# Reordering the VectorE and TensorE instruction order in the quantised feed-forward block, with its helper functions split into smaller steps

A Trainium2 kernel in raw Bass, reviewed for correctness before it was run.

## The reference

~~~python
import numpy as np
import jax
import jax.numpy as jnp
def _softmax(x, axis=-1):
    return jax.nn.softmax(x, axis=axis)
def _gelu(x):
    return jax.nn.gelu(x, approximate=True)
def _silu(x):
    return jax.nn.silu(x)
def _sigmoid(x):
    return jax.nn.sigmoid(x)
def _layernorm(x, axis=-1, eps=1e-05):
    m = jnp.mean(x, axis=axis, keepdims=True)
    v = jnp.var(x, axis=axis, keepdims=True)
    return (x - m) / jnp.sqrt(v + eps)
def _scatter_add(tgt, idx, src, axis=0):
    return tgt.at[idx].add(src)
def _segment_sum(src, seg, n):
    return jax.ops.segment_sum(src, seg, n)
kernel_name = 'mk_perceiver_d1_seqx_r4_3a2d67'
def setup_inputs(seed: int=0):
    np.random.seed(seed)
    _w = jnp.asarray
    def _rec_inputs():
        import jax
        import jax.numpy as jnp
        _rk = jax.random.key(seed)
        x = -0.0002928 + 1 * jax.random.normal(jax.random.fold_in(_rk, 1), (64, 64, 256), jnp.float32)
        _lenS = 64 - jax.random.randint(jax.random.fold_in(_rk, 7), (64,), 0, max(1, 64 // 4) + 1, jnp.int32)
        _lenS2 = 256 - jax.random.randint(jax.random.fold_in(_rk, 8), (64,), 0, max(1, 256 // 4) + 1, jnp.int32)
        _ctx_1024P = jax.random.normal(jax.random.fold_in(_rk, 11), (64, 16, 256), jnp.float32)
        _ctx_1024c = jax.random.dirichlet(jax.random.fold_in(_rk, 511), 0.3 * jnp.ones((16,), jnp.float32), (64, 256))
        _ctx_1024t = jnp.einsum('bsk,bkd->bsd', _ctx_1024c, _ctx_1024P)
        _ctx_1024t = _ctx_1024t * jax.lax.rsqrt(jnp.mean(jnp.square(_ctx_1024t)) + 1e-12) * 0.953939
        ctx_1024 = -1.39393e-06 + 0.999914 * (_ctx_1024t + 0.3 * jax.random.normal(jax.random.fold_in(_rk, 611), (64, 256, 256), jnp.float32))
        return (x, ctx_1024)
    x, ctx_1024 = _rec_inputs()
    def _L0_xattn_setup():
        import jax, jax.numpy as jnp
        import numpy as np
        D_MODEL = 256
        N_HEADS = 16
        D_KEYS = D_MODEL // N_HEADS
        key = jax.random.key(seed)
        ks = jax.random.split(key, 11)
        B, L, S = (2, 512, 512)
        inp = {'queries': jax.random.normal(ks[0], (B, L, D_MODEL), dtype=jnp.float32), 'keys': jax.random.normal(ks[1], (B, S, D_MODEL), dtype=jnp.float32), 'values': jax.random.normal(ks[2], (B, S, D_MODEL), dtype=jnp.float32), 'Wq': jax.random.normal(ks[3], (D_MODEL, D_MODEL), dtype=jnp.float32) / np.sqrt(D_MODEL), 'bq': jax.random.normal(ks[4], (D_MODEL,), dtype=jnp.float32) / np.sqrt(D_MODEL), 'Wk': jax.random.normal(ks[5], (D_MODEL, D_MODEL), dtype=jnp.float32) / np.sqrt(D_MODEL), 'bk': jax.random.normal(ks[6], (D_MODEL,), dtype=jnp.float32) / np.sqrt(D_MODEL), 'Wv': jax.random.normal(ks[7], (D_MODEL, D_MODEL), dtype=jnp.float32) / np.sqrt(D_MODEL), 'bv': jax.random.normal(ks[8], (D_MODEL,), dtype=jnp.float32) / np.sqrt(D_MODEL), 'Wo': jax.random.normal(ks[9], (D_MODEL, D_MODEL), dtype=jnp.float32) / np.sqrt(D_MODEL), 'bo': jax.random.normal(ks[10], (D_MODEL,), dtype=jnp.float32) / np.sqrt(D_MODEL)}
        return inp
    _L0_xattn_all = _L0_xattn_setup()
    _L0_xattn_in = {k: v for k, v in _L0_xattn_all.items() if k in ('Wq', 'bq', 'Wk', 'bk', 'Wv', 'bv', 'Wo', 'bo')}
    del _L0_xattn_all
    def _L0_attn_setup():
        import jax, jax.numpy as jnp
        import numpy as np
        D_MODEL = 256
        N_HEADS = 16
        D_HEAD = D_MODEL // N_HEADS
        key = jax.random.key(seed)
        ks = jax.random.split(key, 5)
        s = 0.02
        return {'x': jax.random.normal(ks[0], (4, 512, D_MODEL), dtype=jnp.float32), 'w_qkv': jax.random.normal(ks[1], (D_MODEL, 3 * D_MODEL), dtype=jnp.float32) * s, 'b_qkv': jnp.zeros((3 * D_MODEL,), dtype=jnp.float32), 'w_out': jax.random.normal(ks[2], (D_MODEL, D_MODEL), dtype=jnp.float32) * s, 'b_out': jnp.zeros((D_MODEL,), dtype=jnp.float32)}
    _L0_attn_all = _L0_attn_setup()
    _L0_attn_in = {k: v for k, v in _L0_attn_all.items() if k in ('w_qkv', 'b_qkv', 'w_out', 'b_out')}
    del _L0_attn_all
    def _L0_ffn_setup():
        import jax, jax.numpy as jnp
        import numpy as np
        HIDDEN = 256
        INNER = 1024
        def _weight_quant(w):
            scale = 1.0 / jnp.clip(jnp.mean(jnp.abs(w)), 1e-05)
            wq = jnp.clip(jnp.round(w * scale), -1.0, 1.0) / scale
            return w + jax.lax.stop_gradient(wq - w)
        def _act_quant(x):
            scale = 127.0 / jnp.clip(jnp.max(jnp.abs(x), axis=-1, keepdims=True), 1e-05)
            xq = jnp.clip(jnp.round(x * scale), -128.0, 127.0) / scale
            return x + jax.lax.stop_gradient(xq - x)
        def _bitlinear(x, w):
            return jnp.einsum('bsi,oi->bso', _act_quant(x), _weight_quant(w))
        key = jax.random.key(seed)
        k0, k1, k2, k3 = jax.random.split(key, 4)
        x = jax.random.normal(k0, (4, 512, HIDDEN), dtype=jnp.float32)
        w_gate = jax.random.normal(k1, (INNER, HIDDEN), dtype=jnp.float32) / np.sqrt(HIDDEN)
        w_up = jax.random.normal(k2, (INNER, HIDDEN), dtype=jnp.float32) / np.sqrt(HIDDEN)
        w_down = jax.random.normal(k3, (HIDDEN, INNER), dtype=jnp.float32) / np.sqrt(INNER)
        return {'x': x, 'w_gate': w_gate, 'w_up': w_up, 'w_down': w_down}
    _L0_ffn_all = _L0_ffn_setup()
    _L0_ffn_in = {k: v for k, v in _L0_ffn_all.items() if k in ('w_gate', 'w_up', 'w_down')}
    del _L0_ffn_all
    return {'x': x, 'ctx_1024': ctx_1024, 'L0_xattn_Wq': _L0_xattn_in['Wq'], 'L0_xattn_bq': _L0_xattn_in['bq'], 'L0_xattn_Wk': _L0_xattn_in['Wk'], 'L0_xattn_bk': _L0_xattn_in['bk'], 'L0_xattn_Wv': _L0_xattn_in['Wv'], 'L0_xattn_bv': _L0_xattn_in['bv'], 'L0_xattn_Wo': _L0_xattn_in['Wo'], 'L0_xattn_bo': _L0_xattn_in['bo'], 'L0_attn_w_qkv': _L0_attn_in['w_qkv'], 'L0_attn_b_qkv': _L0_attn_in['b_qkv'], 'L0_attn_w_out': _L0_attn_in['w_out'], 'L0_attn_b_out': _L0_attn_in['b_out'], 'L0_ffn_w_gate': _L0_ffn_in['w_gate'], 'L0_ffn_w_up': _L0_ffn_in['w_up'], 'L0_ffn_w_down': _L0_ffn_in['w_down']}
def reference(x, ctx_1024, L0_xattn_Wq, L0_xattn_bq, L0_xattn_Wk, L0_xattn_bk, L0_xattn_Wv, L0_xattn_bv, L0_xattn_Wo, L0_xattn_bo, L0_attn_w_qkv, L0_attn_b_qkv, L0_attn_w_out, L0_attn_b_out, L0_ffn_w_gate, L0_ffn_w_up, L0_ffn_w_down):
    import jax
    import jax.numpy as jnp
    def _L0_xattn_ref(queries, keys, values, Wq, bq, Wk, bk, Wv, bv, Wo, bo):
        import jax, jax.numpy as jnp
        import numpy as np
        D_MODEL = 256
        N_HEADS = 16
        D_KEYS = D_MODEL // N_HEADS
        B, L, _ = queries.shape
        S = keys.shape[1]
        H, E = (N_HEADS, D_KEYS)
        scale = E ** (-0.5)
        q = (queries @ Wq.T + bq).reshape(B, L, H, E)
        k = (keys @ Wk.T + bk).reshape(B, S, H, E)
        v = (values @ Wv.T + bv).reshape(B, S, H, E)
        scores = jnp.einsum('blhe,bshe->bhls', q, k)
        attn = jax.nn.softmax(scores * scale, axis=-1)
        out = jnp.einsum('bhls,bshe->blhe', attn, v).reshape(B, L, H * E)
        return out @ Wo.T + bo
    def _L0_attn_ref(x, w_qkv, b_qkv, w_out, b_out):
        import jax, jax.numpy as jnp
        import numpy as np
        D_MODEL = 256
        N_HEADS = 16
        D_HEAD = D_MODEL // N_HEADS
        B, T, C = x.shape
        qkv = x @ w_qkv + b_qkv
        q, k, v = jnp.split(qkv, 3, axis=-1)
        def heads(t):
            return t.reshape(B, T, N_HEADS, D_HEAD).transpose(0, 2, 1, 3)
        q, k, v = (heads(q), heads(k), heads(v))
        att = jnp.einsum('bhqd,bhkd->bhqk', q, k) / jnp.sqrt(jnp.float32(D_HEAD))
        causal = jnp.tril(jnp.ones((T, T), dtype=bool))
        att = jnp.where(causal, att, -jnp.inf)
        att = jax.nn.softmax(att, axis=-1)
        y = jnp.einsum('bhqk,bhkd->bhqd', att, v)
        y = y.transpose(0, 2, 1, 3).reshape(B, T, C)
        return y @ w_out + b_out
    def _L0_ffn_ref(x, w_gate, w_up, w_down):
        import jax, jax.numpy as jnp
        import numpy as np
        HIDDEN = 256
        INNER = 1024
        def _weight_quant(w):
            scale = 1.0 / jnp.clip(jnp.mean(jnp.abs(w)), 1e-05)
            wq = jnp.clip(jnp.round(w * scale), -1.0, 1.0) / scale
            return w + jax.lax.stop_gradient(wq - w)
        def _act_quant(x):
            scale = 127.0 / jnp.clip(jnp.max(jnp.abs(x), axis=-1, keepdims=True), 1e-05)
            xq = jnp.clip(jnp.round(x * scale), -128.0, 127.0) / scale
            return x + jax.lax.stop_gradient(xq - x)
        def _bitlinear(x, w):
            return jnp.einsum('bsi,oi->bso', _act_quant(x), _weight_quant(w))
        gate = jax.nn.silu(_bitlinear(x, w_gate))
        up = _bitlinear(x, w_up)
        return _bitlinear(gate * up, w_down)
    x = x + _L0_xattn_ref(_layernorm(x, axis=-1), ctx_1024, ctx_1024, L0_xattn_Wq, L0_xattn_bq, L0_xattn_Wk, L0_xattn_bk, L0_xattn_Wv, L0_xattn_bv, L0_xattn_Wo, L0_xattn_bo)
    x = x + _L0_attn_ref(_layernorm(x, axis=-1), L0_attn_w_qkv, L0_attn_b_qkv, L0_attn_w_out, L0_attn_b_out)
    x = x + _L0_ffn_ref(_layernorm(x, axis=-1), L0_ffn_w_gate, L0_ffn_w_up, L0_ffn_w_down)
    return x
_drawn_inputs = setup_inputs
def setup_inputs(seed=0):
    import zlib
    import numpy as np
    out = dict(_drawn_inputs(seed))
    spreads = {'L0_attn_b_qkv': (0.0, 0.287), 'L0_attn_b_out': (0.0, 0.1)}
    factors = {'L0_xattn_bq': 4.361, 'L0_xattn_bk': 8.0}
    for name, (base, spread) in spreads.items():
        noise = np.random.default_rng([zlib.crc32(name.encode()), seed]).standard_normal(out[name].shape)
        drawn = base * np.exp(spread * noise) if base else spread * noise
        out[name] = jnp.asarray(drawn.astype(out[name].dtype))
    for name, factor in factors.items():
        out[name] = (out[name] * factor).astype(out[name].dtype)
    return out
~~~

## The kernel before

This version passed the check below.

Parts that the change does not touch are left out, as marked.

~~~python
import concourse.bass as bass
from concourse import mybir
from contextlib import ExitStack
F32 = mybir.dt.float32
BF16 = mybir.dt.bfloat16
F32R = mybir.dt.float32r
ALU = mybir.AluOpType
ACT = mybir.ActivationFunctionType
AX = mybir.AxisListType
P = 128
L = 64
S = 256
D = 256
H = 16
E = D // H
KT = D // P
PAIRS = H // 2
INNER = 1024
IT = INNER // P
EPS = 1e-5
ROUND = 12582912.0
def block_kernel(nc, x, ctx_t, wq, bq, wk, bk, wv, bv, wo, bo, w_qkv, b_qk, b_v2, w_out, b_out,
                 w_gate, w_up, w_down, ident, q_mask, q_mask8, h_mask, causal, out):
    B = x.shape[0]
    NT = B * L // P
# ... lines 26 to 29 left out
    with ctx:
        def sb(name, shape, dt=F32):
            return ctx.enter_context(nc.sbuf_tensor(name, shape, dt))
        def sem(name):
            return ctx.enter_context(nc.semaphore(name))
        psum = ctx.enter_context(nc.psum_tensor("psum", [P, 8, 512], F32))
# ... lines 36 to 183 left out
        def pe_xt(pe, t):
            pe.wait_ge(xn_done, t + 1)
            if not isinstance(t, int) or t > 1:
                pe.wait_ge(y_ev, t - 1)
            for k in range(KT):
# ... lines 189 to 204 left out
                for n, (w, c) in enumerate(((wkh, ch), (wkh, cl), (wkl, ch))):
                    for k in range(KT):
                        last = nc.tensor.matmul(k_ps[:, m, :], w[:, k, cols], c[s][:, k, :],
                                                start=n + k == 0, stop=n == 2 and k == KT - 1)
            last.then_inc(k_mm, 1)
        def pe_v(pe, t, s):
            b = t * 2 + s
            pe.wait_ge(ch_done, b + 1)
            pe.wait_ge(cl_done, b + 1)
            pe.wait_ge(v_ev, b)
            if not isinstance(t, int) or t > 0:
                pe.wait_ge(r_ev, b - 1)
            for kh in range(2):
                keys = slice(kh * P, (kh + 1) * P)
                for n, (c, w) in enumerate(((ch, wvh), (ch, wvl), (cl, wvh))):
                    for k in range(KT):
                        last = nc.tensor.matmul(v_ps[:, kh, :], c[s][:, k, keys], w[:, k, :],
                                                start=n + k == 0, stop=n == 2 and k == KT - 1)
            last.then_inc(v_mm, 1)
        def pe_scores(pe, t, s):
            b = t * 2 + s
            pe.wait_ge(k_ev, b * 4 + 4)
            pe.wait_ge(kl_ev, b * 4 + 4)
            pe.wait_ge(qbd_done, b * 3 + 3)
            for g in range(4):
                m = g // 2
                if not isinstance(b, int) or b > 0:
                    pe.wait_ge((pt_dve, pt_act)[g % 2], b * 2 + m - 1)
                for u in range(2):
                    heads = slice(2 * u, 2 * u + 2)
                    out_s = sp[g][:, u * S:(u + 1) * S]
                    nc.tensor.matmul(out_s, qbh[s][g % 2][:, m, heads, :].rearrange("p a q -> p (a q)"),
                                     kx[g % 2][:, m, :], start=True, stop=False)
                    last = nc.tensor.matmul(
                        out_s, qbl[s][rows(g), m, heads, :].rearrange("p a q -> p (a q)"),
                        kx[g % 2][rows(g), m, :], start=False, stop=True)
                last.then_inc(s_mm, 1)
        def pe_transpose(pe, t, s):
            b = t * 2 + s
            for g in range(4):
                pe.wait_ge(exp_done, b * 8 + 2 * g + 2)
                for u in range(2):
                    for kh in range(2):
                        c = (2 * u + kh) * P
                        last = nc.tensor.transpose(sp[g][:, c:c + P],
                                                   probs[:, 2 * g + u, kh * P:(kh + 1) * P], id_sb[:])
                last.then_inc(t_mm, 1)
        def pe_r(pe, t, s, last_one=False):
            b = t * 2 + s
            pe.wait_ge(rm_done, b + 1)
            if not last_one:
                pe.wait_ge(v_ev, b + 2)
            for m in range(KT):
                last = nc.tensor.transpose(r_ps[:, m, :], rm[:, m, :], id_sb[:])
            last.then_inc(r_mm, 1)
        def pe_pv(pe, t, s):
            b = t * 2 + s
            pe.wait_ge(v_ev, b + 1)
            pe.wait_ge(o_ev, b)
            for m in range(KT):
                pe.wait_ge(pt_dve, b * 2 + m + 1)
                pe.wait_ge(pt_act, b * 2 + m + 1)
                for kh in range(2):
                    for c in range(4):
                        j = 4 * m + c
                        last = nc.tensor.matmul(op[32 * c:32 * c + 32, m * P:(m + 1) * P],
                                                v_sb[s][:, kh, 32 * j:32 * j + 32],
                                                probsT[:, j, kh, :], start=kh == 0, stop=kh == 1)
            last.then_inc(pv_mm, 1)
        def pe_out(pe, t, last_tile):
            pe.wait_ge(o_ev, t * 2 + 2)
            pe.wait_ge(ql_ev, t * 2 + (2 if last_tile else 4))
            for k in range(KT):
                last = nc.tensor.matmul(y_ps, oT[:, k, :], wo_sb[:, k, :],
                                        start=k == 0, stop=k == KT - 1)
            last.then_inc(y_mm, 1)
        def dve_stats(v, t, src, arrived=None):
            if arrived is not None:
                v.wait_ge(arrived[0], arrived[1])
            v.wait_ge(stats_s[0], t * 3)
            v.wait_ge(xn_s[0], t)
            nc.vector.bn_stats(stat[:], src).then_inc(stats_s[0], 1)
            v.drain()
            nc.vector.bn_aggr(mv[:], stat[:]).then_inc(stats_s[0], 1)
            v.wait_ge(stats_s[0], t * 3 + 2)
            v.wait_ge(rstd_s[0], t)
            nc.vector.tensor_scalar(vare[:], mv[:, 1:2], EPS, None, ALU.add).then_inc(stats_s[0], 1)
        stats_s, xn_s, rstd_s = [stats], [xn_done], [rstd_done]
        def dve_xn(v, t, src, free, per_tile=1):
            v.wait_ge(rstd_s[0], t + 1)
            v.wait_ge(free, t * per_tile)
            nc.vector.tensor_scalar(xn[:], src, mv[:, 0:1], rstd[:, 0:1],
                                    ALU.subtract, ALU.mult).then_inc(xn_s[0], 1)
        def dve_v(v, t, s):
            v.wait_ge(v_mm, t * 2 + s + 1)
            nc.vector.tensor_tensor(v_sb[s][:], v_ps, bv_sb[:].unsqueeze(1).to_broadcast([P, 2, D]),
                                    ALU.add).then_inc(v_ev, 1)
        def dve_k(v, t, s):
            b = t * 2 + s
            for hb in range(2):
                v.wait_ge(k_ev, b * 4 + 2 * hb + 2)
                for m in range(KT):
                    nc.vector.scalar_tensor_tensor(
                        kx[hb][half(1 - hb), m, :], k_ps[half(hb), m, :], bk_sb[half(hb), m:m + 1],
                        kx[hb][half(hb), m, :].bitcast(F32), ALU.add,
                        ALU.subtract).then_inc(kl_ev, 1)
        def dve_q(v, t):
            v.wait_ge(qbd_done, t * 6)
            v.wait_ge(q_ev, t * 2 + 2)
            for m in range(KT):
                nc.vector.scalar_tensor_tensor(ql[:, m, :], q_ps[:, m, :], bq_sb[:, m:m + 1],
                                               qh[:, m, :].bitcast(F32), ALU.add,
                                               ALU.subtract).then_inc(ql_ev, 1)
            for hb in range(2):
                for to in range(2):
                    nc.vector.tensor_copy(qd[hb][half(to)], qh[half(hb)].bitcast(F32))\
                      .then_inc(qd_done, 1)
        def dve_pt(v, t, s, groups=(0, 2)):
            b = t * 2 + s
            for g in groups:
                v.wait_ge(t_mm, b * 4 + g + 1)
                nc.vector.tensor_copy(probsT[:, 2 * g:2 * g + 2, :, :].rearrange("p a b c -> p (a b c)"),
                                      sp[g]).then_inc(pt_dve, 1)
        def dve_inverse(v, t, s):
            b = t * 2 + s
            v.wait_ge(exp_done, b * 8 + 8)
            v.wait_ge(rm_done, b)
            nc.vector.reciprocal(rinv[:], rsum[:]).then_inc(inv_done, 1)
        def dve_o(v, t, s):
            b = t * 2 + s
            v.wait_ge(pv_mm, b + 1)
            v.wait_ge(r_ev, b + 1)
            v.wait_ge(o_ev, b)
            nc.vector.tensor_tensor(o_prod[:], o_ps, r_sb[:], ALU.mult).then_inc(op_done, 1)
            v.wait_ge(op_done, b + 1)
            nc.vector.tensor_tensor(oT[:, :, s * L:(s + 1) * L], o_prod[:, :, 0, :],
                                    o_prod[:, :, 1, :], ALU.add).then_inc(o_ev, 1)
        def dve_y(v, t):
            v.wait_ge(y_mm, t + 1)
            v.wait_ge(xb_done, t + 1)
            r = x_all[:, bass.ds(t, 1), :].rearrange("p a d -> p (a d)")
            nc.vector.tensor_tensor(r, y_ps, r, ALU.add).then_inc(y_ev, 1)
        def dve_max(v, t, s):
            b = t * 2 + s
            for g in range(4):
                v.wait_ge(s_mm, b * 4 + g + 1)
                nc.vector.tensor_reduce(nmax[:, 2 * g:2 * g + 2],
                                        sp[g].rearrange("p (u s) -> p u s", u=2), AX.X, ALU.max,
                                        negate=True).then_inc(max_done, 1)
        def act_xt(a, t):
            a.wait_ge(xt_mm, t + 1)
            nc.scalar.activation(xnT[:], xt_ps, ACT.Copy).then_inc(xt_ev, 1)
        def act_q(a, t):
            a.wait_ge(q_mm, t + 1)
            a.wait_ge(qd_done, t * 4)
            a.wait_ge(ql_ev, t * 2)
            for m in range(KT):
                nc.scalar.activation(qh[:, m, :], q_ps[:, m, :], ACT.Identity,
                                     bias=bq_sb[:, m:m + 1]).then_inc(q_ev, 1)
        def act_c(a, t, s):
            a.wait_ge(c_in[s], (t + 1) * 16)
            if not isinstance(t, int) or t > 0:
                a.wait_ge(v_mm, t * 2 + s - 1)
                a.wait_ge(k_mm, t * 2 + s - 1)
# ... lines 369 to 381 left out
        def act_r(a, t, s):
# ... lines 383 to 385 left out
            nc.scalar.activation(r_sb[:].rearrange("p m h q -> p m (h q)"), r_ps,
                                 ACT.Copy).then_inc(r_ev, 1)
        def act_exp(a, t, s, before=None, q_of=None):
            b = t * 2 + s
            a.wait_ge(inv_done, b)
            for g in range(4):
                if g == 2 and q_of is not None:
                    act_q(a, q_of)
                if g == (2 if s == 0 else 3) and before is not None:
                    act_r(a, *before)
                a.wait_ge(max_done, b * 4 + g + 1)
# ... lines 397 to 409 left out
        def pool_qbd(p, t, s):
            if not isinstance(t, int) or t > 0:
                p.wait_ge(s_mm, t * 8 + 4 * s - 4)
            for q, qb, ready, count in ((qd[0], qbh[s][0], qd_done, 2), (qd[1], qbh[s][1], qd_done, 4),
# ... lines 414 to 432 left out
        with nc.Block() as block:
            @block.sync
            def _(sp_):
                sp_.dma_start(x_sb[:], x_v[0]).then_inc(x_in, 16)
                sp_.dma_start(c_sb[0][:], c_v[0, 0]).then_inc(c_in[0], 16)
                for dst, src in SET1:
                    sp_.dma_start(dst, src).then_inc(w1_in, 16)
                sp_.dma_start(c_sb[1][:], c_v[0, 1]).then_inc(c_in[1], 16)
                for dst, src in SET2:
                    sp_.dma_start(dst, src).then_inc(w2_in, 16)
                for dst, src in SET3:
                    sp_.dma_start(dst, src).then_inc(w3_in, 16)
                with sp_.Fori(0, NT - 1) as t:
                    sp_.wait_ge(xn_done, t + 1)
# ... lines 447 to 490 left out
            def _(v):
                nc.vector.memset(minus_half[:], -0.5).then_inc(const_set, 1)
                nc.vector.memset(ones[:], 1.0).then_inc(const_set, 1)
                nc.vector.memset(v2[:], 0.0).then_inc(const_set, 1)
                dve_stats(v, 0, x_sb[:], (x_in, 16))
                dve_xn(v, 0, x_sb[:], xt_mm)
                v.wait_ge(w1_in, 16 * len(SET1))
# ... lines 498 to 506 left out
                def body(t, first, last):
                    if not first:
                        dve_o(v, t - 1, 1)
                    if not last:
                        dve_stats(v, t + 1, x_sb[:], (x_in, (t + 2) * 16))
                    dve_inverse(v, t, 0)
                    if not last:
# ... lines 514 to 538 left out
            def _(a):
# ... lines 540 to 546 left out
                def body(t, last):
# ... lines 548 to 551 left out
                    if not last:
                        act_c(a, t + 1, 0)
                    act_exp(a, t, 1, (t, 0), None if last else t + 1)
                    if not last:
                        act_k(a, t + 1, 0)
# ... lines 557 to 633 left out
        y2_ps = bank[7][:, 0:D]
        at = lambda t: x_all[:, bass.ds(t, 1), :].rearrange("p a d -> p (a d)")
        wb = [wg_b[:].rearrange("p k n -> p (k n)"), wu_b[:].rearrange("p k n -> p (k n)"),
              wd_b[:].rearrange("p k n -> p (k n)")]
# ... lines 638 to 658 left out
        def dve_wternary(v, i):
# ... lines 660 to 663 left out
            for n in range(2):
                half = slice(n * INNER, (n + 1) * INNER)
                nc.vector.tensor_scalar(wb[i][:, half], w_raw[i][:, half], -ROUND, None,
                                        ALU.add).then_inc(wq_step, 1)
        def pe_xt2(pe, t):
# ... lines 669 to 744 left out
        def dve_y2(v, t):
            v.wait_ge(y2_mm, t + 1)
            v.wait_ge(xb2_done, t + 1)
            nc.vector.tensor_tensor(at(t), y2_ps, at(t), ALU.add).then_inc(y2_ev, 1)
        def dve_v2(v, t, par):
            v.wait_ge(v2_mm, t + 1)
            if not isinstance(t, int) or t > 1:
                v.wait_ge(v2_ev, t * 4 - 4)
            nc.vector.tensor_tensor(v2b[par][:], v2_ps, bv2_sb[:], ALU.add).then_inc(v2b_done, 1)
# ... lines 754 to 756 left out
        def act_qk(a, t, par):
            a.wait_ge(qk_mm, t + 1)
            if not isinstance(t, int) or t > 1:
                a.wait_ge(s2_mm, t - 1)
            for m in range(2 * KT):
# ... lines 762 to 791 left out
        def pool_xb2(p, t):
            p.wait_ge(xn2_done, t + 1)
            nc.gpsimd.tensor_tensor(at(t), at(t), bout_sb[:], ALU.add).then_inc(xb2_done, 1)
        with nc.Block() as block:
            @block.tensor
# ... lines 797 to 831 left out
            def _(v):
# ... lines 833 to 836 left out
                for t in range(3):
                    dve_stats(v, t, at(t))
                    dve_xn(v, t, at(t), xt2_mm)
                    if t > 0:
                        dve_v2(v, t - 1, t - 1)
                dve_max2(v, 0)
                dve_sub2(v, 0)
                def body(t, par, first=False, ahead3=True, ahead2=True, ahead1=True,
                         scale=False, ternary=None):
                    if ahead3:
                        dve_stats(v, t + 3, at(t + 3))
                    dve_sum2(v, t)
                    if ahead3:
                        dve_xn(v, t + 3, at(t + 3), xt2_mm)
                    if ahead2:
                        dve_v2(v, t + 2, par)
                    if scale:
                        dve_wscale(v)
                    if ternary is not None:
                        dve_wternary(v, ternary)
                    if ahead1:
# ... lines 858 to 874 left out
            def _(a):
# ... lines 876 to 881 left out
                act_exp2(a, 0)
                def body(t, par, ahead3=True, ahead2=True, ahead1=True, sums=(), rounded=None):
                    if ahead2:
                        act_qk(a, t + 2, par)
                    for i in sums:
                        act_wabs(a, i)
                    if rounded is not None:
                        act_wround(a, rounded)
                    act_pt2(a, t)
                    if ahead3:
                        act_xt2(a, t + 3)
                    if ahead1:
                        act_exp2(a, t + 1)
                        act_v2(a, t + 1, 1 - par)
                body(0, 0, sums=(0, 1))
                body(1, 1, sums=(2,))
                with a.Fori(1, NT // 2 - 2) as n:
                    body(n * 2, 0)
                    body(n * 2 + 1, 1)
                body(NT - 4, 0, rounded=0)
                body(NT - 3, 1, ahead3=False, rounded=1)
                body(NT - 2, 0, ahead3=False, ahead2=False, rounded=2)
                body(NT - 1, 1, ahead3=False, ahead2=False, ahead1=False)
            @block.gpsimd
            def _(p):
                p.wait_ge(w2_in, 16 * len(SET2))
                pool_rstd(p, 0)
                pool_xb2(p, 0)
                pool_rstd(p, 1)
                pool_kbd8(p, 0, 0)
                pool_xb2(p, 1)
                pool_rstd(p, 2)
                pool_kbd8(p, 1, 1)
                pool_xb2(p, 2)
                def body(t, par, ahead3=True, ahead2=True):
                    if ahead3:
                        pool_rstd(p, t + 3)
                    pool_norm2(p, t)
                    if ahead2:
                        pool_kbd8(p, t + 2, par)
                    if ahead3:
                        pool_xb2(p, t + 3)
                body(0, 0)
                body(1, 1)
                with p.Fori(1, NT // 2 - 2) as n:
                    body(n * 2, 0)
                    body(n * 2 + 1, 1)
                body(NT - 4, 0)
                body(NT - 3, 1, ahead3=False)
                body(NT - 2, 0, ahead3=False, ahead2=False)
                body(NT - 1, 1, ahead3=False, ahead2=False)
        stats3 = sem("stats3")
        rstd3_done = sem("rstd3_done")
        xn3_done = sem("xn3_done")
        aq = sem("aq")
        fgu_done = sem("fgu_done")
        xs_done = sem("xs_done")
        xq_done = sem("xq_done")
        xqt_mm = sem("xqt_mm")
        xqt_ev = sem("xqt_ev")
        gate_mm = sem("gate_mm")
        up_mm = sem("up_mm")
        silu_done = sem("silu_done")
        hid_done = sem("hid_done")
        up_ev = sem("up_ev")
        hqs = sem("hqs")
        fd_done = sem("fd_done")
        hs_done = sem("hs_done")
        hq_done = sem("hq_done")
        ht_mm = sem("ht_mm")
        ht_ev = sem("ht_ev")
        down_mm = sem("down_mm")
        fin_done = sem("fin_done")
        out_done = [sem(f"out_done{s}") for s in range(2)]
        stats_s, xn_s, rstd_s = [stats3], [xn3_done], [rstd3_done]
        xqt_ps = bank[0][:, 0:D].rearrange("p (k t) -> p k t", k=KT)
        g_ps, u_ps, h_ps = bank[1:3], bank[3:5], bank[5:7]
        d_ps = bank[7][:, 0:D]
        def dve_scale_x(v, t):
            v.wait_ge(xn3_done, t + 1)
            nc.vector.tensor_reduce(amax[:], xn[:], AX.X, ALU.max,
                                    apply_absolute_value=True).then_inc(aq, 1)
            v.wait_ge(aq, t * 3 + 1)
            nc.vector.tensor_scalar(amaxc[:], amax[:], EPS, 1.0 / 127.0, ALU.max,
                                    ALU.mult).then_inc(aq, 1)
            v.wait_ge(aq, t * 3 + 2)
            v.wait_ge(xs_done, t)
            nc.vector.reciprocal(ascale[:], amaxc[:]).then_inc(aq, 1)
        def dve_fgu(v, t, par):
            v.wait_ge(aq, t * 3 + 2)
            if not isinstance(t, int) or t > 1:
                v.wait_ge(up_ev, t * 2 - 2)
            nc.vector.tensor_scalar(fgu[par][:], w_mean[:, 0:2], amaxc[:, 0:1], None,
                                    ALU.mult).then_inc(fgu_done, 1)
        def dve_clip_x(v, t):
            v.wait_ge(xs_done, t + 1)
            nc.vector.tensor_scalar(xq[:], xq[:], ROUND + 127.0, ROUND - 128.0, ALU.min,
                                    ALU.max).then_inc(xq_done, 1)
        def dve_hmax(v, t, par):
            v.wait_ge(hid_done, t * 2 + 2)
            nc.vector.tensor_reduce(hmax[:], hid[par], AX.X, ALU.max,
                                    apply_absolute_value=True).then_inc(hqs, 1)
        def dve_scale_h(v, t):
            v.wait_ge(hqs, t * 3 + 1)
            nc.vector.tensor_scalar(hmaxc[:], hmax[:], EPS, 1.0 / 127.0, ALU.max,
                                    ALU.mult).then_inc(hqs, 1)
            v.wait_ge(hqs, t * 3 + 2)
            v.wait_ge(hs_done, t)
            nc.vector.reciprocal(hscale[:], hmaxc[:]).then_inc(hqs, 1)
        def dve_fd(v, t, par):
            v.wait_ge(hqs, t * 3 + 2)
            if not isinstance(t, int) or t > 1:
                v.wait_ge(fin_done, t - 1)
            nc.vector.tensor_scalar(fd[par][:], hmaxc[:], w_mean[:, 2:3], None,
                                    ALU.mult).then_inc(fd_done, 1)
        def dve_clip_h(v, t):
            v.wait_ge(hs_done, t + 1)
            nc.vector.tensor_scalar(hq[:], hq[:], ROUND + 127.0, ROUND - 128.0, ALU.min,
                                    ALU.max).then_inc(hq_done, 1)
        def dve_fin(v, t, par):
            v.wait_ge(down_mm, t + 1)
            v.wait_ge(fd_done, t + 1)
            v.wait_ge(out_done[par], t * 8 - 8 * par)
            nc.vector.scalar_tensor_tensor(y_sb[par][:], d_ps, fd[par][:, 0:1], at(t), ALU.mult,
                                           ALU.add).then_inc(fin_done, 1)
        def act_scale_x(a, t):
            a.wait_ge(aq, t * 3 + 3)
            a.wait_ge(xqt_mm, t)
            nc.scalar.activation(xq[:], xn[:], ACT.Copy, bias=ROUND,
                                 scale=ascale[:, 0:1]).then_inc(xs_done, 1)
        def act_xqt(a, t):
            a.wait_ge(xqt_mm, t + 1)
            a.wait_ge(up_mm, t * 2)
            nc.scalar.activation(xqT[:], xqt_ps, ACT.Copy, bias=-ROUND).then_inc(xqt_ev, 1)
        def act_silu_up(a, t, par):
            a.wait_ge(fgu_done, t + 1)
            if not isinstance(t, int) or t > 1:
                a.wait_ge(hs_done, t - 1)
            for n in range(2):
                half = slice(n * 512, (n + 1) * 512)
                a.wait_ge(gate_mm, t * 2 + n + 1)
                a.wait_ge(hid_done, t * 2)
                nc.scalar.activation(silu[:, half], g_ps[n], ACT.Silu,
                                     scale=fgu[par][:, 0:1]).then_inc(silu_done, 1)
                a.wait_ge(up_mm, t * 2 + n + 1)
                nc.scalar.activation(hid[par][:, half], u_ps[n], ACT.Copy,
                                     scale=fgu[par][:, 1:2]).then_inc(up_ev, 1)
        def pool_hid(p, t, par):
            for n in range(2):
                half = slice(n * 512, (n + 1) * 512)
                p.wait_ge(up_ev, t * 2 + n + 1)
                nc.gpsimd.tensor_tensor(hid[par][:, half], hid[par][:, half], silu[:, half],
                                        ALU.mult).then_inc(hid_done, 1)
        def act_scale_h(a, t, par):
            a.wait_ge(hqs, t * 3 + 3)
            a.wait_ge(ht_mm, t * 2)
            nc.scalar.activation(hq[:], hid[par], ACT.Copy, bias=ROUND,
                                 scale=hscale[:, 0:1]).then_inc(hs_done, 1)
        def act_ht(a, t):
            for n in range(2):
                a.wait_ge(ht_mm, t * 2 + n + 1)
                a.wait_ge(down_mm, t)
                nc.scalar.activation(hqT[:, 4 * n:4 * n + 4, :].rearrange("p a b -> p (a b)"),
                                     h_ps[n], ACT.Copy, bias=-ROUND).then_inc(ht_ev, 1)
        def pe_xq(pe, t):
            pe.wait_ge(xq_done, t + 1)
            pe.wait_ge(xqt_ev, t)
            for k in range(KT):
                last = nc.tensor.transpose(xqt_ps[:, k, :], xq[:, k * P:(k + 1) * P], id_sb[:])
            last.then_inc(xqt_mm, 1)
        def pe_gate_up(pe, t):
            pe.wait_ge(xqt_ev, t + 1)
            for n in range(2):
                for w, ps, sem_, free in ((wg_b, g_ps, gate_mm, silu_done),
                                          (wu_b, u_ps, up_mm, up_ev)):
                    if not isinstance(t, int) or t > 0:
                        pe.wait_ge(free, t * 2 + n - 1)
                    for k in range(KT):
                        last = nc.tensor.matmul(ps[n], xqT[:, k, :],
                                                w[:, k, n * 512:(n + 1) * 512],
                                                start=k == 0, stop=k == KT - 1)
                    last.then_inc(sem_, 1)
        def pe_ht(pe, t):
            pe.wait_ge(hq_done, t + 1)
            pe.wait_ge(ht_ev, t * 2)
            for n in range(2):
                for c in range(4):
                    f = (4 * n + c) * P
                    last = nc.tensor.transpose(h_ps[n][:, c * P:(c + 1) * P], hq[:, f:f + P],
                                               id_sb[:])
                last.then_inc(ht_mm, 1)
        def pe_down(pe, t):
            pe.wait_ge(fin_done, t)
            for k in range(IT):
                if k % 4 == 0:
                    pe.wait_ge(ht_ev, t * 2 + k // 4 + 1)
                last = nc.tensor.matmul(d_ps, hqT[:, k, :], wd_b[:, k, :],
                                        start=k == 0, stop=k == IT - 1)
            last.then_inc(down_mm, 1)
        with nc.Block() as block:
            @block.sync
            def _(sp_):
                with sp_.Fori(0, NT // 2) as n:
                    for par in range(2):
                        sp_.wait_ge(fin_done, n * 2 + par + 1)
                        sp_.dma_start(out_v[bass.ds(n * 2 + par, 1)].rearrange("a p d -> (a p) d"),
                                      y_sb[par][:]).then_inc(out_done[par], 16)
                for par in range(2):
                    sp_.wait_ge(out_done[par], 16 * (NT // 2))
            @block.tensor
            def _(pe):
                pe_xq(pe, 0)
                pe.wait_ge(wq_step, 9)
                pe_gate_up(pe, 0)
                pe_xq(pe, 1)
                def body(t, ahead2=True, ahead1=True):
                    if ahead1:
                        pe_gate_up(pe, t + 1)
                    if ahead2:
                        pe_xq(pe, t + 2)
                    if not isinstance(t, int) or t > 0:
                        pe_ht(pe, t - 1)
                    if not isinstance(t, int) or t > 1:
                        pe_down(pe, t - 2)
                body(0)
                body(1)
                with pe.Fori(2, NT - 2) as t:
                    body(t)
                body(NT - 2, ahead2=False)
                body(NT - 1, ahead2=False, ahead1=False)
                pe_ht(pe, NT - 1)
                pe_down(pe, NT - 2)
                pe_down(pe, NT - 1)
            @block.vector
            def _(v):
                v.wait_ge(y2_ev, NT)
                for t in range(3):
                    dve_stats(v, t, at(t))
                    dve_xn(v, t, at(t), xs_done)
                    dve_scale_x(v, t)
                    if t < 2:
                        dve_fgu(v, t, t)
                    dve_clip_x(v, t)
                def body(t, par, ahead3=True, ahead2=True):
                    dve_hmax(v, t, par)
                    if ahead3:
                        dve_stats(v, t + 3, at(t + 3))
                    dve_scale_h(v, t)
                    if ahead2:
                        dve_fgu(v, t + 2, par)
                    if ahead3:
                        dve_xn(v, t + 3, at(t + 3), xs_done)
                        dve_scale_x(v, t + 3)
                    if not isinstance(t, int) or t > 1:
                        dve_fin(v, t - 2, par)
                    dve_fd(v, t, par)
                    dve_clip_h(v, t)
                    if ahead3:
                        dve_clip_x(v, t + 3)
                body(0, 0)
                body(1, 1)
                with v.Fori(1, NT // 2 - 2) as n:
                    body(n * 2, 0)
                    body(n * 2 + 1, 1)
                body(NT - 4, 0)
                body(NT - 3, 1, ahead3=False)
                body(NT - 2, 0, ahead3=False, ahead2=False)
                body(NT - 1, 1, ahead3=False, ahead2=False)
                dve_fin(v, NT - 2, 0)
                dve_fin(v, NT - 1, 1)
            @block.scalar
            def _(a):
                act_scale_x(a, 0)
                act_xqt(a, 0)
                act_scale_x(a, 1)
                act_silu_up(a, 0, 0)
                act_xqt(a, 1)
                act_scale_x(a, 2)
                def body(t, par, ahead3=True, ahead2=True, ahead1=True):
                    if ahead1:
                        act_silu_up(a, t + 1, 1 - par)
                    if ahead2:
                        act_xqt(a, t + 2)
                    act_scale_h(a, t, par)
                    if ahead3:
                        act_scale_x(a, t + 3)
                    if not isinstance(t, int) or t > 0:
                        act_ht(a, t - 1)
                body(0, 0)
                body(1, 1)
                with a.Fori(1, NT // 2 - 2) as n:
                    body(n * 2, 0)
                    body(n * 2 + 1, 1)
                body(NT - 4, 0)
                body(NT - 3, 1, ahead3=False)
                body(NT - 2, 0, ahead3=False, ahead2=False)
                body(NT - 1, 1, ahead3=False, ahead2=False, ahead1=False)
                act_ht(a, NT - 1)
            @block.gpsimd
            def _(p):
                for t in range(3):
                    pool_rstd(p, t)
                pool_hid(p, 0, 0)
                def body(t, par, ahead3=True, ahead1=True):
                    if ahead3:
                        pool_rstd(p, t + 3)
                    if ahead1:
                        pool_hid(p, t + 1, 1 - par)
                body(0, 0)
                body(1, 1)
                with p.Fori(1, NT // 2 - 2) as n:
                    body(n * 2, 0)
                    body(n * 2 + 1, 1)
                body(NT - 4, 0)
                body(NT - 3, 1, ahead3=False)
                body(NT - 2, 0, ahead3=False)
_NAMES = ["x", "ctx_t", "wq", "bq", "wk", "bk", "wv", "bv", "wo", "bo", "w_qkv", "b_qk", "b_v2", "w_out",
          "b_out", "w_gate", "w_up", "w_down", "ident", "q_mask", "q_mask8", "h_mask", "causal"]
def kernel(**inputs):
    import numpy as np
    import concourse.bacc as bacc
    from concourse.bass_utils import run_bass_kernel_spmd
    a = {n: np.asarray(v) for n, v in inputs.items()}
    p = np.arange(P)
    q_mask = (((p // E) % 4)[:, None] == np.arange(4)) * np.float32(E ** -0.5)
    q_mask8 = ((p // E)[:, None] == np.arange(8)) * np.float32(E ** -0.5)
    h_mask = (p // L)[:, None] == (np.arange(2 * E) // E)[None, :]
    big = np.float32(3e38)
    causal = np.where(np.arange(L)[None, :] <= (p % L)[:, None], np.float32(0), -big)
    per_partition = lambda b: b.reshape(-1, P).T
    laid = [a["x"], a["ctx_1024"].transpose(0, 2, 1), a["L0_xattn_Wq"].T, per_partition(a["L0_xattn_bq"]),
            a["L0_xattn_Wk"].T, per_partition(a["L0_xattn_bk"]), a["L0_xattn_Wv"].T, a["L0_xattn_bv"],
            a["L0_xattn_Wo"].T, a["L0_xattn_bo"], a["L0_attn_w_qkv"], per_partition(a["L0_attn_b_qkv"][:2 * D]),
            a["L0_attn_b_qkv"][2 * D:],
            a["L0_attn_w_out"], a["L0_attn_b_out"], a["L0_ffn_w_gate"].T, a["L0_ffn_w_up"].T,
            a["L0_ffn_w_down"].T, np.eye(P, dtype=np.float32), q_mask.astype(np.float32),
            q_mask8.astype(np.float32), h_mask.astype(np.float32),
            causal.astype(np.float32)]
    nc = bacc.Bacc("TRN2", target_bir_lowering=False, num_devices=1)
    arrays, args = {}, []
    for name, v in zip(_NAMES, laid):
        v = np.ascontiguousarray(v)
        arrays[f"in_{name}"] = v
        args.append(nc.dram_tensor(f"in_{name}", v.shape, mybir.dt.from_np(v.dtype),
                                   kind="ExternalInput").ap())
    out = nc.dram_tensor("out", a["x"].shape, F32, kind="ExternalOutput").ap()
# ... lines 1228 to 1231 left out
~~~

## The change

The change reschedules the third block, the ternary-weight, quantised-activation FFN, so that fewer dependent VectorE instructions stand directly behind each other. Helpers are split (`dve_mean`/`dve_vare`, `dve_absmax_x`/`dve_scale_x`, `dve_unit_h`/`dve_scale_h`), and independent work is placed in the gaps: the previous tile's `dve_fd`, `dve_fgu` and `dve_fin`. `dve_fd` for a tile moves into the next trip, with a wait on `fd_done` protecting `hmaxc`. On TensorE the down projection of tile t-2 now goes ahead of the transposes of tile t-1, so that `dve_fin` is ready sooner.

~~~diff
--- before.py
+++ after.py
@@ -278,15 +278,19 @@
                 last = nc.tensor.matmul(y_ps, oT[:, k, :], wo_sb[:, k, :],
                                         start=k == 0, stop=k == KT - 1)
             last.then_inc(y_mm, 1)
         def dve_stats(v, t, src, arrived=None):
+            dve_mean(v, t, src, arrived)
+            dve_vare(v, t)
+        def dve_mean(v, t, src, arrived=None):
             if arrived is not None:
                 v.wait_ge(arrived[0], arrived[1])
             v.wait_ge(stats_s[0], t * 3)
             v.wait_ge(xn_s[0], t)
             nc.vector.bn_stats(stat[:], src).then_inc(stats_s[0], 1)
             v.drain()
             nc.vector.bn_aggr(mv[:], stat[:]).then_inc(stats_s[0], 1)
+        def dve_vare(v, t):
             v.wait_ge(stats_s[0], t * 3 + 2)
             v.wait_ge(rstd_s[0], t)
             nc.vector.tensor_scalar(vare[:], mv[:, 1:2], EPS, None, ALU.add).then_inc(stats_s[0], 1)
         stats_s, xn_s, rstd_s = [stats], [xn_done], [rstd_done]
@@ -956,12 +960,13 @@
         stats_s, xn_s, rstd_s = [stats3], [xn3_done], [rstd3_done]
         xqt_ps = bank[0][:, 0:D].rearrange("p (k t) -> p k t", k=KT)
         g_ps, u_ps, h_ps = bank[1:3], bank[3:5], bank[5:7]
         d_ps = bank[7][:, 0:D]
-        def dve_scale_x(v, t):
+        def dve_absmax_x(v, t):
             v.wait_ge(xn3_done, t + 1)
             nc.vector.tensor_reduce(amax[:], xn[:], AX.X, ALU.max,
                                     apply_absolute_value=True).then_inc(aq, 1)
+        def dve_scale_x(v, t):
             v.wait_ge(aq, t * 3 + 1)
             nc.vector.tensor_scalar(amaxc[:], amax[:], EPS, 1.0 / 127.0, ALU.max,
                                     ALU.mult).then_inc(aq, 1)
             v.wait_ge(aq, t * 3 + 2)
@@ -980,12 +985,14 @@
         def dve_hmax(v, t, par):
             v.wait_ge(hid_done, t * 2 + 2)
             nc.vector.tensor_reduce(hmax[:], hid[par], AX.X, ALU.max,
                                     apply_absolute_value=True).then_inc(hqs, 1)
-        def dve_scale_h(v, t):
+        def dve_unit_h(v, t):
             v.wait_ge(hqs, t * 3 + 1)
+            v.wait_ge(fd_done, t)
             nc.vector.tensor_scalar(hmaxc[:], hmax[:], EPS, 1.0 / 127.0, ALU.max,
                                     ALU.mult).then_inc(hqs, 1)
+        def dve_scale_h(v, t):
             v.wait_ge(hqs, t * 3 + 2)
             v.wait_ge(hs_done, t)
             nc.vector.reciprocal(hscale[:], hmaxc[:]).then_inc(hqs, 1)
         def dve_fd(v, t, par):
@@ -1098,12 +1105,12 @@
                     if ahead1:
                         pe_gate_up(pe, t + 1)
                     if ahead2:
                         pe_xq(pe, t + 2)
+                    if not isinstance(t, int) or t > 1:
+                        pe_down(pe, t - 2)
                     if not isinstance(t, int) or t > 0:
                         pe_ht(pe, t - 1)
-                    if not isinstance(t, int) or t > 1:
-                        pe_down(pe, t - 2)
                 body(0)
                 body(1)
                 with pe.Fori(2, NT - 2) as t:
                     body(t)
@@ -1117,25 +1124,32 @@
                 v.wait_ge(y2_ev, NT)
                 for t in range(3):
                     dve_stats(v, t, at(t))
                     dve_xn(v, t, at(t), xs_done)
+                    dve_absmax_x(v, t)
                     dve_scale_x(v, t)
                     if t < 2:
                         dve_fgu(v, t, t)
                     dve_clip_x(v, t)
                 def body(t, par, ahead3=True, ahead2=True):
                     dve_hmax(v, t, par)
                     if ahead3:
-                        dve_stats(v, t + 3, at(t + 3))
-                    dve_scale_h(v, t)
+                        dve_mean(v, t + 3, at(t + 3))
+                    if not isinstance(t, int) or t > 0:
+                        dve_fd(v, t - 1, 1 - par)
+                    if ahead3:
+                        dve_vare(v, t + 3)
+                    dve_unit_h(v, t)
                     if ahead2:
                         dve_fgu(v, t + 2, par)
+                    dve_scale_h(v, t)
                     if ahead3:
                         dve_xn(v, t + 3, at(t + 3), xs_done)
-                        dve_scale_x(v, t + 3)
+                        dve_absmax_x(v, t + 3)
                     if not isinstance(t, int) or t > 1:
                         dve_fin(v, t - 2, par)
-                    dve_fd(v, t, par)
+                    if ahead3:
+                        dve_scale_x(v, t + 3)
                     dve_clip_h(v, t)
                     if ahead3:
                         dve_clip_x(v, t + 3)
                 body(0, 0)
@@ -1146,8 +1160,9 @@
                 body(NT - 4, 0)
                 body(NT - 3, 1, ahead3=False)
                 body(NT - 2, 0, ahead3=False, ahead2=False)
                 body(NT - 1, 1, ahead3=False, ahead2=False)
+                dve_fd(v, NT - 1, 1)
                 dve_fin(v, NT - 2, 0)
                 dve_fin(v, NT - 1, 1)
             @block.scalar
             def _(a):
~~~

## The check

The check is the build for the chip, then a run in the instruction-level simulator with its race detector on. The run must end, and the outputs must be finite and agree with the reference within bounds. The ways it can end:

A. it passes
B. a data race: two accesses to the same memory (SBUF, PSUM or DRAM) that nothing orders, a PSUM bank conflict among them
C. a semaphore race: a wait that different increments can meet, or an increment or clear that is not ordered with a wait and can change what the wait sees
D. deadlock or hang: instructions wait on each other for ever, whether the build finds the cycle, the simulator stops, or the run times out
E. NaN or inf turns up in an output or on the way
F. wrong values: finite, but they differ from the reference by more than the check allows
G. a read of memory that was never written or still holds another tile's data, or an access out of bounds
H. the build refuses the kernel: no space, an operand or instruction that the hardware rules do not allow, or a check of the builder such as low-precision accumulation
I. the chip stops the program with an error

## The review, before the run

NT is 64·64/128 = 32. The arithmetic is untouched; the risk lies in buffer lifetimes, counts and cycles.

**`hmaxc`, the place that deserves the least trust.** It is one buffer, and its value now lives across a body boundary.
- `dve_unit_h(t)` writes it. `dve_scale_h(t)` reads it, and so does `dve_fd(t)`, now in body t+1.
- In body t, `dve_fd(v, t - 1, 1 - par)` stands before `dve_unit_h(v, t)`, so it still sees tile t-1.
- The overwrite is held by the new `v.wait_ge(fd_done, t)`. Calls fd(0..t-1) give exactly t increments; at t=0 the wait is for 0.
- The other old reader, the reciprocal of t-1, is closed. `dve_clip_h(t-1)` waits `hs_done` ≥ t, and ScalarE raised that only after `hqs` ≥ 3t.
- The VectorE page of the Trainium skill says the pipeline drain does not make a same-engine read-after-write safe. The read in `dve_fd(t-1)` has its own wait, `hqs` ≥ 3(t-1)+2.

**`fd[par]`.**
- fd(t-1) waits `fin_done` ≥ t-2, so fin(t-3), the last reader of that buffer, has finished; it ran in body t-1.
- fin(t-2) waits `fd_done` ≥ t-1, met by fd(t-2) in body t-1.
- First loop trip (n=1, t=2): fd(1,1) waits `fin_done` ≥ 0.
- Tail: body(31) does fd(30,0) and fin(29,1). The added `dve_fd(v, NT - 1, 1)` waits `fin_done` ≥ 30, which is met, and `hqs` ≥ 95. Then fin(30) and fin(31) need `fd_done` 31 and 32. There are 32 fd calls in all, with matching parities.

**`hqs`, `aq`, `stats3`.** Each still gets three VectorE increments per tile in the old order.
- hmax, unit, reciprocal reach 3t+1, 3t+2, 3t+3.
- absmax, clip and reciprocal do the same on `aq`.
- The prologue calls `dve_absmax_x` before `dve_scale_x`, so `aq` is not short there.

**`amaxc`.** `dve_fgu(t+2)` still precedes `dve_scale_x(t+3)`, so it reads the right tile. Completion of absmax(t+3), issued after fgu, is awaited before the overwrite, as before.

**`mv`, `vare`, `stat`.** `dve_mean` keeps the waits and the drain. `dve_vare` keeps `stats` ≥ 3t+2 and the `rstd` wait. fd(t-1) between them touches none of these. `dve_stats` expands to the old sequence for blocks one and two. The closures see the rebound `stats_s`, `xn_s`, `rstd_s`.

**TensorE order.** Body t is now gate_up(t+1), xq(t+2), down(t-2), ht(t-1).
- down(t-2) needs `ht_ev` ≥ 2(t-2)+2, from `act_ht(t-2)` in ScalarE body t-1, fed by ht(t-2) in PE body t-1.
- It also needs `fin_done` ≥ t-2, from VectorE body t-1.
- `act_ht(t-1)` may overwrite `hqT` only after `down_mm` ≥ t-1.
- Bank 7 (`d_ps`) is held by `fin_done`. Banks 5 and 6 (`h_ps`) are held by `ht_ev` ≥ 2(t-1).

**Deadlock.** The new edge is that `dve_scale_x(t+3)` stands behind fin(t-2), so `act_scale_x(t+3)` now depends on down(t-2) in PE body t.
- Everything PE does up to that point needs only ScalarE and VectorE bodies t-1: `xqt_ev` ≥ t+2, `silu_done` and `up_ev` ≥ 2t+2, `xq_done` ≥ t+3, `ht_ev`, `fin_done`.
- `act_scale_h(t)` waits ht(t-1), whose needs are also in bodies t-1.
- Pool's rstd(t+3) needs vare(t+3), preceded only by satisfied waits.
- Tail: ht(31) needs `ht_ev` ≥ 62, so `act_ht(30)`, which needs `down_mm` ≥ 30; body(31) gave that with down(29). down(30) then frees `act_ht(31)`. No cycle.

**Others.** No shape, dtype, allocation or semaphore is added. `y_sb` is still held by `out_done`; `hq`, `xq` and `xn` keep their waits. Loop expressions such as `(n*2 - 1)*3 + 2` are of forms already used, and no wait value goes negative.

What is left is the hidden lines, for instance a later helper that reuses a new name.

Chances: A 93%, B 2%, C 1%, D 2%, E 0.3%, F 1%, G 0.2%, H 0.4%, I 0.1%.

Forecast: A.

## The result

The version passed the check.

## An earlier try

An earlier version of this change failed with a data race:

~~~text
RaceCondition: Single-core race (core 0)
WRITE(hmaxc) without proper synchronization with prior op READ(hmaxc) which is DVE instruction #1663, but this WRITE is only synchronized with DVE instructions through #1661.
Prior Instruction I-3123 : DVE TensorScalarPtr wait:S[hqs]>=2 out=[dt.float32@fd0_set:[[1, 128], [1, 1]]] in=[dt.float32@hmaxc_set:[[1, 128], [1, 1]], dt.float32@w_mean_set+2:[[3, 128], [1, 1]]] op0=AluOpType.mult reverse0=False op1=AluOpType.bypass reverse1=False apply_transpose=False is_tensor_scalar_addr=False is_scalar_tensor_tensor=False is_tensor_tensor_scan=False negate_second_output=False  update:S[fd_done]++1
Current Instruction I-3125 : DVE TensorScalarPtr wait:S[hqs]>=4 out=[dt.float32@hmaxc_set:[[1, 128], [1, 1]]] in=[dt.float32@hmax_set:[[1, 128], [1, 1]], 0.00001, 0.007874015748031496] op0=AluOpType.max reverse0=False op1=AluOpType.mult reverse1=False apply_transpose=False is_tensor_scalar_addr=False is_scalar_tensor_tensor=False is_tensor_tensor_scan=False negate_second_output=False  update:S[hqs]++1
~~~

From that version to this one:

~~~diff
--- before.py
+++ after.py
@@ -982,18 +982,19 @@
             v.wait_ge(xs_done, t + 1)
             nc.vector.tensor_scalar(xq[:], xq[:], ROUND + 127.0, ROUND - 128.0, ALU.min,
                                     ALU.max).then_inc(xq_done, 1)
         def dve_hmax(v, t, par):
             v.wait_ge(hid_done, t * 2 + 2)
             nc.vector.tensor_reduce(hmax[:], hid[par], AX.X, ALU.max,
                                     apply_absolute_value=True).then_inc(hqs, 1)
         def dve_unit_h(v, t):
             v.wait_ge(hqs, t * 3 + 1)
+            v.wait_ge(fd_done, t)
             nc.vector.tensor_scalar(hmaxc[:], hmax[:], EPS, 1.0 / 127.0, ALU.max,
                                     ALU.mult).then_inc(hqs, 1)
         def dve_scale_h(v, t):
             v.wait_ge(hqs, t * 3 + 2)
             v.wait_ge(hs_done, t)
             nc.vector.reciprocal(hscale[:], hmaxc[:]).then_inc(hqs, 1)
         def dve_fd(v, t, par):
             v.wait_ge(hqs, t * 3 + 2)
             if not isinstance(t, int) or t > 1:
@@ -1129,24 +1130,24 @@
                     if t < 2:
                         dve_fgu(v, t, t)
                     dve_clip_x(v, t)
                 def body(t, par, ahead3=True, ahead2=True):
                     dve_hmax(v, t, par)
                     if ahead3:
                         dve_mean(v, t + 3, at(t + 3))
                     if not isinstance(t, int) or t > 0:
                         dve_fd(v, t - 1, 1 - par)
-                    dve_unit_h(v, t)
                     if ahead3:
                         dve_vare(v, t + 3)
-                    dve_scale_h(v, t)
+                    dve_unit_h(v, t)
                     if ahead2:
                         dve_fgu(v, t + 2, par)
+                    dve_scale_h(v, t)
                     if ahead3:
                         dve_xn(v, t + 3, at(t + 3), xs_done)
                         dve_absmax_x(v, t + 3)
                     if not isinstance(t, int) or t > 1:
                         dve_fin(v, t - 2, par)
                     if ahead3:
                         dve_scale_x(v, t + 3)
                     dve_clip_h(v, t)
                     if ahead3:
~~~

## Why

The one place shown to fail is `hmaxc`, and the earlier try decides what was at stake there. `hmaxc` is a single buffer. `dve_unit_h(t)` writes it, and `dve_scale_h(t)` and `dve_fd(t)` read it.

**The race in the earlier try.** The write had `wait:S[hqs]>=4`, which is `t * 3 + 1` at t=1, so it is `dve_unit_h(1)`. The read had `wait:S[hqs]>=2` and wrote `fd0`, so it is `dve_fd(0)`. Both stand in `body(1, 1)`. `hqs` reaches 4 when `dve_hmax(1)` completes, and that instruction stands ahead of `dve_fd(0)`. The wait therefore says nothing about `dve_fd(0)`, and the tool reports that the write is "only synchronized with DVE instructions through #1661" while the read is #1663.

**Why the version before the change was ordered.** There `dve_fd(v, t, par)` ran in body t, ahead of `dve_hmax(t+1)`. The next write's wait on `hqs`, met by `dve_hmax(t+1)`, covered every earlier VectorE instruction, the read included. Moving `dve_fd` past `dve_hmax` removed that cover without touching any wait.

**Why this version is ordered.** `v.wait_ge(fd_done, t)` in `dve_unit_h` restores the order. Calls `dve_fd(0)` to `dve_fd(t-1)` raise `fd_done` to exactly t, and the last of them stands earlier in the same body. The other reader, the reciprocal of t-1, is still covered: `hqs` ≥ 3t+1 includes its increment, the 3t-th.

The step from the earlier try also put `dve_unit_h` behind `dve_vare` and `dve_scale_h` behind `dve_fgu`. By the waits, that reordering does not order the pair. `dve_vare(t+3)` waits for `stats_s[0]` at 3(t+3)+2, raised by `bn_aggr`, which stands before `dve_fd(t-1)`. Neither the wait alone nor the reordering alone was run.

**`amaxc`, the same pattern.** `dve_fgu(t+2)` reads it and `dve_scale_x(t+3)` overwrites it, waiting only for `aq` ≥ 3(t+3)+1. `dve_absmax_x(t+3)` raises that count, and it stands after `dve_fgu(t+2)`, so the read is covered. Placing `dve_fgu` between `dve_absmax_x` and `dve_scale_x` would lose the cover as `hmaxc` lost it (not run).

**`fd[par]`.** It is now written one body later. `dve_fd(t-1)` waits `fin_done` ≥ t-2, so fin(t-3), the last reader of that buffer, is finished. `dve_fin(t-2)` waits `fd_done` ≥ t-1, given in body t-1. The last call, `dve_fd(v, NT - 1, 1)`, brings the increments to 32. Without it, the final `dve_fin(v, NT - 1, 1)` would wait for a 32nd increment that never comes (not run).

**TensorE order.** `pe_down(t-2)` needs `ht_ev` ≥ 2t-2, from `act_ht(t-2)`. That is fed by `pe_ht(t-2)` in PE body t-1, so it stands ahead. Had the moved call been `pe_down(t-1)`, it would stand before `pe_ht(t-1)` in TensorE's own order and wait for its result for ever (not run).

**The new edge on VectorE.** `dve_fin(t-2)` now stands before `dve_scale_x(t+3)`. It waits for `pe_down(t-2)`, which stands behind `pe_gate_up(t+1)` and `pe_xq(t+2)`. Those need `xqt_ev` ≥ t+2, `silu_done` and `up_ev` up to 2t+2, and `xq_done` ≥ t+3, all produced in bodies t-1 of ScalarE and VectorE. No cycle closes.

The evidence does not settle which of these waits are needed beyond `fd_done`. It also does not show whether the new order is faster.

## On a chip

The pass leaves open whether the chip gives the same result and whether the reorder saves time; no chip run or timing is shown. The VectorE page of the Trainium skill measures stale reads when a VectorE read follows a write with no wait. It does not measure a write following a read, the case the race detector reported, so it is unknown whether the earlier try would have gone wrong on silicon.

## The review in hindsight

The forecast was right. The deciding step was to name `hmaxc` as the place deserving least trust, note that its value now lives across a body boundary, and count `fd_done` against the new wait: "Calls fd(0..t-1) give exactly t increments". The earlier try failed on exactly that pair of accesses.

One small gap remains. The review did not say what had ordered this pair before the change: `dve_hmax(t+1)` stood after `dve_fd(t)`, so the `hqs` wait covered it. Saying so would show why the `hqs` wait alone no longer orders the pair.

Its closing of the reciprocal by way of `dve_clip_h` and `hs_done` is right. A shorter route exists: the count `hqs` ≥ 3t+1 already includes the reciprocal's increment.

## What to carry to other kernels

When a reader is moved later in one engine's stream, look for the wait that guards the next overwrite of its buffer and find which instruction raises that count. If that instruction now stands before the reader, the wait no longer covers it, even though reader and writer share an engine and stand in program order. Give the reader's own completion count to the writer, and check that the count is exact on the first trip, in the loop and in the tail.
